# A change to a kernel

A Trainium2 kernel in raw Bass. Each change is traced through the code before it is run; then its result is given, and at the end why.

## The inputs

From the reference program:

~~~python
kernel_name = 'mk_early_fusion_d1_tok_img1024_r4_2feb24'
~~~

The reference program's inputs, by name, type and shape:

~~~text
x: float32 [16, 3, 96, 96]
txt: float32 [16, 77, 256]
L0_tok_W: float32 [256, 768]
L0_tok_b: float32 [256]
L0_tok_cls_token: float32 [1, 1, 256]
L0_tok_pos_embedding: float32 [1, 37, 256]
L0_attn_W_q: float32 [256, 256]
L0_attn_b_q: float32 [256]
L0_attn_W_k: float32 [256, 256]
L0_attn_b_k: float32 [256]
L0_attn_W_v: float32 [256, 256]
L0_attn_b_v: float32 [256]
L0_attn_W_a: float32 [256, 256]
L0_attn_b_a: float32 [256]
L0_ffn_Wr: float32 [256, 8]
L0_ffn_br: float32 [8]
L0_ffn_W1: float32 [8, 256, 512]
L0_ffn_b1: float32 [8, 512]
L0_ffn_W2: float32 [8, 512, 256]
L0_ffn_b2: float32 [8, 256]
~~~

## The kernel

This version passes the check below. Parts that the changes do not touch are left out, as marked.

~~~python
# ... lines 1 to 10 stand in the diff
    B, C, IMG, _ = x.shape
    _, TXT, D = txt.shape
    PATCH = 16
    SIDE = IMG // PATCH
    NP = SIDE * SIDE
    NI = NP + 1
    T = NI + TXT
    PD = tok_w.shape[1]
    KT = PD // P
    KD = D // P
    E, _, H = w_1.shape
    KH = H // P
    GB = 4
    NG = B // GB
# ... lines 25 to 30 stand in the diff
            return ctx.enter_context(nc.sbuf_tensor(name, shape, dt))
        def sem(name):
# ... lines 33 to 88 stand in the diff
        iota_ready = sem("iota_ready")
        consts_ready = sem("consts_ready")
        tokw_in = sem("tokw_in")
        x_in = [sem(f"x_in{c}") for c in range(C)]
        w_in = sem("w_in")
        small_in = sem("small_in")
# ... lines 95 to 100 left out
        tok_mm = sem("tok_mm")
# ... lines 102 to 118 left out
        num_mm = sem("num_mm")
        fin_done = sem("fin_done")
        stats2_done = sem("stats2_done")
        rstd2_done = sem("rstd2_done")
        norm2_done = sem("norm2_done")
        y2T_mm = sem("y2T_mm")
        y2T_done = sem("y2T_done")
        router_mm = sem("router_mm")
        logit_done = sem("logit_done")
# ... lines 128 to 148 stand in the diff
        def _(sp):
            sp.dma_start(tok_w_rows[:], tok_w.rearrange("(m p) d -> p m d", p=P)).then_inc(tokw_in, 16)
            for c in range(C):
                for r in range(SIDE):
                    sp.dma_start(x_rows[r * B:(r + 1) * B, c].rearrange("b y w -> b (y w)"),
# ... lines 154 to 170 stand in the diff
            pool.memset(ident[:], 0.0).then_inc(ident_set, 1)
            pool.memset(causal_f[:], 1.0).then_inc(ident_set, 1)
            pool.wait_ge(ident_set, 2)
            pool.affine_select(out=ident[:], in_=ident[:], compare_op=ALU.not_equal, fill=1.0, base=0,
                               pattern=[[-1, P]], channel_multiplier=1).then_inc(ident_ready, 1)
            pool.affine_select(out=causal_f[:], in_=causal_f[:], compare_op=ALU.is_ge, fill=0.0, base=0,
                               pattern=[[1, T]], channel_multiplier=-1).then_inc(causal_ready, 1)
# ... lines 178 to 188 stand in the diff
                    b = s
                    pool.wait_ge(stats1_done, b + 1)
                    pool.tensor_scalar(rstd1[:, b:b + 1], mv1[:, b, 1:2], LN_EPS, None, ALU.add).then_inc(pool_step, 1)
                    steps += 1
                    pool.wait_ge(pool_step, steps)
                    pool.tensor_tensor(rstd1[:, b:b + 1], rstd1[:, b:b + 1], neg_half[:], ALU.pow).then_inc(rstd1_done, 1)
                if s >= 5 and (s - 5) % GB == 0 and g < NG:
                    pool.wait_ge(proj_done, 6 * g + 6)
                    pool.tensor_scalar(aT[:], aT[:], A_EPS, None, ALU.add).then_inc(a_done, 1)
                    pool.wait_ge(scan_done, g + 1)
                    pool.tensor_tensor(kT[:, g % 2], kT[:, g % 2], gT[:], ALU.mult).then_inc(wk_done, 1)
                if 0 <= s - 9 < B:
                    b = s - 9
                    pool.wait_ge(stats2_done, b + 1)
                    pool.tensor_scalar(rstd2[:, b:b + 1], mv2[:, b, 1:2], LN_EPS, None, ALU.add).then_inc(pool_step, 1)
# ... lines 204 to 209 stand in the diff
                tiles.append((512, tok_wT[:, 2 * n:2 * n + 2, :], None))
            for c in range(C):
                for half in range(2):
                    for w in range(2):
                        k = 2 * c + half
                        tiles.append((W3 * ROWS, patches[:, k, :, :, w * W3:(w + 1) * W3].rearrange("p b r w -> p w r b"), W3))
# ... lines 216 to 224 left out
        def _(act):
            act.dma_start(w_rows[:, 0], w_q.rearrange("(m p) d -> p m d", p=P)).then_inc(w_in, 16)
            act.dma_start(w_rows[:, 1], w_k.rearrange("(m p) d -> p m d", p=P)).then_inc(w_in, 16)
            act.dma_start(w_rows[:, 2], w_a.rearrange("(m p) d -> p m d", p=P)).then_inc(w_in, 16)
            act.dma_start(w_rows[:, 3], w_v.rearrange("(m p) d -> p m d", p=P)).then_inc(w_in, 16)
            act.dma_start(pos_rows[:], pos[0]).then_inc(rows_in, 16)
            act.dma_start(add_rows[1:NI, :], tok_b.rearrange("(a d) -> a d", a=1).to_broadcast([NP, D])).then_inc(rows_in, 16)
            act.dma_start(add_rows[0:1, :], cls_token[0]).then_inc(rows_in, 16)
# ... lines 233 to 256 stand in the diff
                    g, i = b // GB, b % GB
                    act.wait_ge(yT_mm, b + 1)
                    if g >= 2:
                        act.wait_ge(v_mm, GB * (g - 1))
                    nc.scalar.activation(xT[:, g % 2, :, i * T:(i + 1) * T],
                                         bank[1][:, 0:KD * T].rearrange("p (k t) -> p k t", k=KD),
                                         ACT.Copy).then_inc(xT_done, 1)
                    if i == GB - 1:
                        for j in range(6):
                            w, m = j // 2, j % 2
                            act.wait_ge(proj_mm, 6 * g + j + 1)
                            if j == 0 and g >= 2:
                                act.wait_ge(score_mm, GB * (g - 1))
                            if w == 2 and g >= 1:
                                act.wait_ge(scan_done, g)
                            dst = (qT[:, g % 2, m], kT[:, g % 2, m], aT[:, m])[w]
                            nc.scalar.activation(dst, bank[2 + j % 2][:, 0:GT], ACT.Sigmoid if w == 2 else ACT.Relu,
                                                 bias=bias_cols[:, w, m:m + 1]).then_inc(proj_done, 1)
# ... lines 275 to 296 stand in the diff
            def step(ins):
                ins.then_inc(dve_step, 1)
                steps[0] += 1
                dve.wait_ge(dve_step, steps[0])
            dve.wait_ge(rows_in, 48)
            step(nc.vector.tensor_tensor(pos_rows[:], pos_rows[:], add_rows[:], ALU.add))
            dve.wait_ge(causal_ready, 1)
            nc.vector.tensor_copy(causal[:], causal_f[:]).then_inc(dve_step, 1)
            steps[0] += 1
            for c in range(C):
                dve.wait_ge(x_in[c], 16 * SIDE)
                nc.vector.tensor_copy(x_cols[:, c].rearrange("p w y x -> p y w x"),
                                      x_rows[:, c].rearrange("p y (w x) -> p y w x", x=PATCH)).then_inc(x_sorted, 1)
            for n, (width, dst, parts) in enumerate(setup_tiles()):
# ... lines 311 to 325 stand in the diff
                    nc.vector.tensor_tensor(h[0:NI, b, :], bank[0][0:NI, 0:D], pos_rows[:], ALU.add).then_inc(h0_done, 1)
                    dve.wait_ge(h0_done, b + 1)
                    ln_stats(b, mv1, stats1_done, 0)
# ... lines 329 to 360 left out
                if 0 <= s - 9 < B:
# ... lines 362 to 365 left out
                    nc.vector.scalar_tensor_tensor(out=h[:, b, :], in0=bank[6][0:T, 0:D], scalar=den[:, b % 2, 1:2],
                                                   in1=h[:, b, :], op0=ALU.mult, op1=ALU.add).then_inc(fin_done, 1)
                    dve.wait_ge(fin_done, b + 1)
                    ln_stats(b, mv2, stats2_done, 1)
                if 0 <= s - 10 < B:
                    b = s - 10
                    dve.wait_ge(rstd2_done, b + 1)
# ... lines 373 to 417 stand in the diff
            def tile_free(n):
                if n >= 6:
                    m = n - 6
# ... lines 421 to 423 left out
            for t in range(3):
                tile_free(n)
                for k in range(2):
                    for m in range(KD):
                        ins = nc.tensor.transpose(bank[n % 6][:, (2 * k + m) * P:(2 * k + m + 1) * P],
# ... lines 429 to 455 left out
            for i in range(4):
                tile_free(n)
                for k in range(KD):
                    for m in range(KD):
                        ins = nc.tensor.transpose(bank[n % 6][:, (2 * k + m) * P:(2 * k + m + 1) * P],
                                                  w_rows[:, i, m, k * P:(k + 1) * P], ident[:])
                ins.then_inc(turned, 1)
                n += 1
# ... lines 464 to 477 stand in the diff
                if 0 <= s - 2 < B:
                    b = s - 2
                    g = b // GB
# ... lines 481 to 483 left out
                    for k in range(KD):
                        ins = nc.tensor.transpose(bank[1][:, k * T:(k + 1) * T], y[:, b % 2, k * P:(k + 1) * P], ident[0:T, 0:T])
# ... lines 486 to 504 left out
                if 0 <= s - 8 < B:
# ... lines 506 to 511 left out
                    for k in range(KD):
                        ins = nc.tensor.matmul(bank[5][0:T, 0:T], kT[:, g % 2, k, i * T:(i + 1) * T], qT[:, g % 2, k, i * T:(i + 1) * T],
                                               start=(k == 0), stop=(k == KD - 1))
                    ins.then_inc(score_mm, 1)
                if 0 <= s - 9 < B:
                    b = s - 9
                    pe.wait_ge(mask_done, b + 1)
# ... lines 519 to 524 stand in the diff
                    pe.wait_ge(norm2_done, b + 1)
                    if b:
                        pe.wait_ge(y2T_done, b)
                    for k in range(KD):
                        ins = nc.tensor.transpose(bank[7][:, k * T:(k + 1) * T], y2[:, b % 2, k * P:(k + 1) * P], ident[0:T, 0:T])
                    ins.then_inc(y2T_mm, 1)
                if 0 <= s - 12 < B:
# ... lines 532 to 579 stand in the diff
_OUTS = [((16, 114, 256), 'float32')]
def kernel(**inputs):
    import numpy as _np
    import concourse.bacc as _bacc
    from concourse import mybir as _mybir
    from concourse.bass_utils import run_bass_kernel_spmd as _run
# ... lines 586 to 591 left out
    for i, (shape, dtype) in enumerate(_OUTS):
# ... lines 593 to 597 left out
~~~

## The check

Each version is built for the chip and then run in the instruction-level simulator with its race detector on. The run must end, and the outputs must be finite and agree with the reference within bounds. A version can fail by a data race, a semaphore race, a deadlock, NaN or inf, wrong values, a read of memory that it has not written, or a refusal by the build. The simulator fills memory that was never written with NaN and refuses most reads of bytes that still belong to an earlier tile.

## Change 1, to the kernel above

~~~diff
--- before.py
+++ after.py
@@ -1,10 +1,14 @@
 from contextlib import ExitStack
+import numpy as np
 import concourse.bass as bass
 from concourse import mybir
 F32 = mybir.dt.float32
 U32 = mybir.dt.uint32
+BF16 = mybir.dt.bfloat16
+F32R = mybir.dt.float32r
 ALU = mybir.AluOpType
 ACT = mybir.ActivationFunctionType
+AX = mybir.AxisListType
 P = 128
 def fusion_block(nc, x, txt, tok_w, tok_b, cls_token, pos, w_q, b_q, w_k, b_k, w_v, b_v, w_a, b_a,
                  w_r, b_r, w_1, b_1, w_2, b_2, out):
@@ -25,6 +29,11 @@
     GT = GB * T
     ROWS = B * SIDE
     W3 = SIDE // 2
+    CAP = -(-B * T // P)
+    NBLK = E * CAP + 1
+    NT = (2 * B * T - E) // P + E
+    WCH = KD * H
+    NX = 6
     LN_EPS, A_EPS, DEN_EPS = 1e-5, 1e-6, 1e-6
     with ExitStack() as ctx:
         def sb(name, shape, dt=F32):
@@ -33,56 +42,81 @@
             return ctx.enter_context(nc.semaphore(name))
         bank = [ctx.enter_context(nc.psum_tensor(f"bank{i}", [P, 512], F32)) for i in range(8)]
         ident = sb("ident", [P, P])
-        causal = sb("causal", [P, T], U32)
-        causal_f = sb("causal_f", [P, T])
-        iota8 = sb("iota8", [P, E])
-        x_rows = sb("x_rows", [ROWS, C, PATCH, IMG])
-        x_cols = sb("x_cols", [ROWS, C, SIDE, PATCH, PATCH])
-        patches = sb("patches", [P, KT, B, SIDE, SIDE])
-        tok_w_rows = sb("tok_w_rows", [P, KD, PD])
-        tok_wT = sb("tok_wT", [P, KT, D])
-        w_rows = sb("w_rows", [P, 4, KD, D])
-        wT = sb("wT", [P, 4, KD, D])
+        h = sb("h", [T, B, D])
+        dest_f = sb("dest_f", [T, GB, 2])
+        dest = sb("dest", [T, B, 2], U32)
+        payload = sb("payload", [T, B, 2], U32)
+        top8 = sb("top8", [T, B, 8])
+        idx8 = sb("idx8", [T, GB, 8], U32)
+        idx_f = sb("idx_f", [T, GB, 2])
+        gap = sb("gap", [T, B])
+        gate2 = sb("gate2", [T, 2, B])
+        iota8 = sb("iota8", [T, E])
+        region0 = sb("region0", [T, E])
+        before = sb("before", [T, T], BF16)
+        ones_b = sb("ones_b", [T, T], BF16)
+        picked = sb("picked", [T, 2, GB, E])
+        picked_b = sb("picked_b", [T, B, E], BF16)
+        slot_of = sb("slot_of", [T, GB, E])
+        logit = sb("logit", [T, GB, E])
+        tile_no = sb("tile_no", [NT, 1])
+        steps_of = sb("steps_of", [NT, CAP])
+        counts = sb("counts", [NT, E])
+        over = sb("over", [NT, E, CAP])
+        ntiles = sb("ntiles", [NT, E])
+        upto = sb("upto", [NT, E])
+        passed = sb("passed", [NT, 2, E])
+        of_tile = sb("of_tile", [NT, 3])
+        block_u = sb("block_u", [NT, 1], U32)
+        expert_row = sb("expert_row", [1, NT], U32)
+        ids_u = sb("ids_u", [NT, P], U32)
+        ids_f = sb("ids_f", [NT, P])
+        id_col = sb("id_col", [P, NT])
+        wrap = sb("wrap", [P, NT])
+        put_idx = sb("put_idx", [P, NT], U32)
+        get_idx = sb("get_idx", [P, NT], U32)
+        b1_all = sb("b1_all", [P, E, H])
+        b2_all = sb("b2_all", [P, E, D])
+        raw = sb("raw", [P, 2, WCH])
+        gathered = sb("gathered", [P, NX, D])
         bias_cols = sb("bias_cols", [P, 3, KD])
-        bv_all = sb("bv_all", [T, D])
         br_all = sb("br_all", [T, E])
         wr = sb("wr", [P, KD, E])
-        pos_rows = sb("pos_rows", [NI, D])
-        add_rows = sb("add_rows", [NI, D])
-        tokT = sb("tokT", [P, KD, B, NI])
-        h = sb("h", [T, B, D])
         stats = sb("stats", [T, 2, 6])
         mv1 = sb("mv1", [T, B, 2])
         mv2 = sb("mv2", [T, B, 2])
         rstd1 = sb("rstd1", [T, B])
         rstd2 = sb("rstd2", [T, B])
         neg_half = sb("neg_half", [T, 1])
-        y = sb("y", [T, 2, D])
-        y2 = sb("y2", [T, 2, D])
-        xT = sb("xT", [P, 2, KD, GT])
-        qT = sb("qT", [P, 2, KD, GT])
-        kT = sb("kT", [P, 2, KD, GT])
-        aT = sb("aT", [P, KD, GT])
-        gT = sb("gT", [P, KD, GT])
-        zeros = sb("zeros", [P, T])
-        v = sb("v", [T, 2 * GB, D + 1])
-        sT = sb("sT", [T, 2, T])
         den = sb("den", [T, 2, 2])
-        y2T = sb("y2T", [P, KD, B * T])
-        top8 = sb("top8", [T, B, 8])
-        idx8 = sb("idx8", [T, B, 8], U32)
-        logit = sb("logit", [T, 2, E])
-        idx_f = sb("idx_f", [T, B, 2])
-        gap = sb("gap", [T, B])
-        gate2 = sb("gate2", [T, 2, B])
-        onehot = sb("onehot", [T, 2, B, E])
-        gates = sb("gates", [T, B, E])
-        gatesT = sb("gatesT", [E, 2, T])
-        b2_rows = sb("b2_rows", [E, D])
-        b1_cols = sb("b1_cols", [P, E, KH])
-        w1s = sb("w1s", [P, 2, KD, H])
-        w2s = sb("w2s", [P, 2, KH, D])
-        hT = sb("hT", [P, 2, KH, GT])
+        def size(tensors):
+            return sum(mybir.dt.size(dt) * int(np.prod(shape[1:])) for _, shape, dt in tensors)
+        def shared(firsts, thens):
+            assert size(firsts) <= size(thens), (size(firsts), size(thens))
+            with ExitStack() as inner:
+                first = [inner.enter_context(nc.sbuf_tensor(*t)) for t in firsts]
+            return first, [ctx.enter_context(nc.sbuf_tensor(*t)) for t in thens]
+        tokens_only = [("w_rows", [P, 4, KD, D], F32), ("add_rows", [NI, D], F32), ("y", [T, 2, D], F32), ("y2", [T, 2, D], F32),
+                       ("zero_rows", [P, D], F32), ("empty_ids", [NBLK, P], U32), ("causal", [P, T], U32),
+                       ("causal_f", [P, T], F32), ("bv_all", [T, D], F32), ("pos_rows", [NI, D], F32)]
+        experts_only = [("xT_hi", [P, 2, KD, P], F32R), ("xT_lo", [P, 2, KD, P], F32R), ("h_rows", [P, 2, H], F32),
+                        ("hT_hi", [P, 2, KH, P], F32R), ("hT_lo", [P, 2, KH, P], F32R), ("y_rows", [P, 2, D], F32)]
+        (w_rows, add_rows, y, y2, zero_rows, empty_ids, causal, causal_f, bv_all, pos_rows), \
+            (xT_hi, xT_lo, h_rows, hT_hi, hT_lo, y_rows) = shared(tokens_only, experts_only)
+        weights = [("weights", [P, E, 2, 2, WCH], F32R)]
+        patches_only = [("x_rows", [ROWS, C, PATCH, IMG], F32), ("x_cols", [ROWS, C, SIDE, PATCH, PATCH], F32),
+                        ("patches", [P, KT, B, SIDE, SIDE], F32), ("tok_w_rows", [P, KD, PD], F32), ("tok_wT", [P, KT, D], F32)]
+        gap_words = (size(weights) // 2 - size(patches_only)) // 4
+        attention_only = [("wT", [P, 4, KD, D], F32), ("xT", [P, 2, KD, GT], F32), ("qT", [P, 2, KD, GT], F32),
+                          ("kT", [P, 2, KD, GT], F32), ("aT", [P, KD, GT], F32), ("gT", [P, KD, GT], F32),
+                          ("v", [T, 2 * GB, D + 1], F32), ("tokT", [P, KD, B, NI], F32), ("y2T", [P, 2, KD, T], F32),
+                          ("sT", [T, 2, T], F32), ("zeros", [P, T], F32)]
+        (x_rows, x_cols, patches, tok_w_rows, tok_wT, _, wT, xT, qT, kT, aT, gT, v, tokT, y2T, sT, zeros), (w_all,) = shared(
+            patches_only + [("between", [P, gap_words], F32)] + attention_only, weights)
+        back = gathered[0:T, 0:4, :].rearrange("t (i k) d -> t i k d", i=2)
+        x_tok = nc.dram_tensor("x_tok", [B * T + P, D], F32).ap()
+        slot_ids = nc.dram_tensor("slot_ids", [NBLK * P, 1], U32).ap()
+        y_tok = nc.dram_tensor("y_tok", [2 * B * T + P, D], F32).ap()
         ident_set = sem("ident_set")
         ident_ready = sem("ident_ready")
         causal_ready = sem("causal_ready")
@@ -128,21 +162,48 @@
         top_done = sem("top_done")
         gap_done = sem("gap_done")
         gate_sig = sem("gate_sig")
-        gates_done = sem("gates_done")
-        gT_mm = sem("gT_mm")
-        gT_done = sem("gT_done")
-        b2_mm = sem("b2_mm")
-        b2_added = sem("b2_added")
         dve_step = sem("dve_step")
         pool_step = sem("pool_step")
-        w1_in = [sem(f"w1_in{i}") for i in range(2)]
-        w2_in = [sem(f"w2_in{i}") for i in range(2)]
+        zeroed = sem("zeroed")
+        empty_in = sem("empty_in")
+        x_tok_put = [sem(f"x_tok_put{i}") for i in range(2)]
+        bias_in = sem("bias_in")
+        picked_done = sem("picked_done")
+        rank_mm = sem("rank_mm")
+        slot_read = sem("slot_read")
+        dest_done = sem("dest_done")
+        ids_put = sem("ids_put")
+        count_mm = sem("count_mm")
+        block_done = sem("block_done")
+        expert_mm = sem("expert_mm")
+        expert_done = sem("expert_done")
+        ids_in = sem("ids_in")
+        ids_f_done = sem("ids_f_done")
+        ids_mm = sem("ids_mm")
+        idx_done = sem("idx_done")
+        raw_in = [sem(f"raw_in{i}") for i in range(2)]
+        hi_done = sem("hi_done")
+        lo_done = sem("lo_done")
+        got = [sem(f"got{i}") for i in range(2)]
+        put = [sem(f"put{i}") for i in range(2)]
+        tx_mm = sem("tx_mm")
+        xhi_done = sem("xhi_done")
+        xlo_done = sem("xlo_done")
         up_mm = sem("up_mm")
-        up_done = sem("up_done")
+        h_done = sem("h_done")
+        th_mm = sem("th_mm")
+        hhi_done = sem("hhi_done")
+        hlo_done = sem("hlo_done")
         down_mm = sem("down_mm")
-        down_done = sem("down_done")
+        y_done = sem("y_done")
+        back_in = [sem(f"back_in{i}") for i in range(4)]
+        mixed = sem("mixed")
         stored = sem("stored")
-        SLOTS = B + 12
+        SLOTS = B + 13
+        NCH = 2 * E
+        EARLY = NCH // 2
+        def w_part(n, part):
+            return w_all[:, n // 2, part, n % 2, :]
         NSETUP = 3 + C * 2 * 2 + 4
         block = ctx.enter_context(nc.Block())
         @block.sync
@@ -154,17 +215,41 @@
                                  x[:, c, r * PATCH:(r + 1) * PATCH, :].rearrange("b y w -> b (y w)")).then_inc(x_in[c], 16)
             for b in range(B):
                 sp.dma_start(h[NI:T, b, :], txt[b]).then_inc(txt_in, 16)
-            def load_expert(e):
-                sp.dma_start(w1s[:, e % 2], w_1[e].rearrange("(k p) n -> p k n", p=P)).then_inc(w1_in[e % 2], 16)
-                sp.dma_start(w2s[:, e % 2], w_2[e].rearrange("(k p) n -> p k n", p=P)).then_inc(w2_in[e % 2], 16)
-            load_expert(0)
-            load_expert(1)
-            for e in range(2, E):
-                sp.wait_ge(down_mm, (e - 1) * B)
-                load_expert(e)
+            sp.wait_ge(zeroed, 2)
+            sp.dma_start(x_tok[B * T:B * T + P], zero_rows[:]).then_inc(empty_in, 16)
+            sp.dma_start(slot_ids.rearrange("(n p) a -> n (p a)", p=P), empty_ids[:]).then_inc(empty_in, 16)
+            sp.dma_start(b1_all[:], b_1.rearrange("(a e) n -> a e n", a=1).to_broadcast([P, E, H])).then_inc(bias_in, 16)
+            sp.dma_start(b2_all[:], b_2.rearrange("(a e) n -> a e n", a=1).to_broadcast([P, E, D])).then_inc(bias_in, 16)
+            def load_matrix(n):
+                if n >= 2:
+                    sp.wait_ge(lo_done, n - 1)
+                m, w = (w_1, w_2)[n % 2], n // 2
+                sp.dma_start(raw[:, n % 2].rearrange("p (k n) -> p k n", k=(KD, KH)[n % 2]),
+                             m[w].rearrange("(k p) n -> p k n", p=P)).then_inc(raw_in[n % 2], 16)
+            load_matrix(0)
+            load_matrix(1)
+            n = 2
             for b in range(B):
-                sp.wait_ge(down_done, (E - 1) * B + b + 1)
-                sp.dma_start(out[b], h[:, b, :]).then_inc(stored, 16)
+                sp.wait_ge(norm2_done, b + 1)
+                sp.dma_start(x_tok[b * T:(b + 1) * T], y2[:, b % 2]).then_inc(x_tok_put[b % 2], 16)
+                if n < EARLY and b >= 1:
+                    load_matrix(n)
+                    n += 1
+            while n < NCH:
+                load_matrix(n)
+                n += 1
+            for i in range(2):
+                sp.wait_ge(put[i], 16 * (NT // 2))
+            for b in range(B):
+                if b >= 2:
+                    sp.wait_ge(mixed, b - 1)
+                for k in range(2):
+                    sp.dma_start(back[:, b % 2, k], y_tok[(k * B + b) * T:(k * B + b + 1) * T]).then_inc(back_in[2 * (b % 2) + k], 16)
+                if b:
+                    sp.wait_ge(mixed, b)
+                    sp.dma_start(out[b - 1], h[:, b - 1, :]).then_inc(stored, 16)
+            sp.wait_ge(mixed, B)
+            sp.dma_start(out[B - 1], h[:, B - 1, :]).then_inc(stored, 16)
             sp.wait_ge(stored, 16 * B)
         @block.gpsimd
         def _(pool):
@@ -178,11 +263,41 @@
             pool.iota(iota8[:], pattern=[[1, E]], base=0, channel_multiplier=0,
                       allow_small_or_imprecise_dtypes=True).then_inc(iota_ready, 1)
             pool.memset(neg_half[:], -0.5).then_inc(pool_step, 1)
+            pool.memset(zero_rows[:], 0.0).then_inc(zeroed, 1)
+            pool.iota(empty_ids[:], pattern=[[1, P]], base=2 * B * T, channel_multiplier=0).then_inc(zeroed, 1)
             pool.memset(zeros[:], 0.0).then_inc(consts_ready, 1)
             pool.memset(v[:, :, D:D + 1], 1.0).then_inc(consts_ready, 1)
             pool.memset(sT[:], 0.0).then_inc(consts_ready, 1)
             pool.memset(tokT[:, :, :, 0:1], 0.0).then_inc(consts_ready, 1)
-            steps = 1
+            pool.iota(payload[:], pattern=[[T, B], [B * T, 2]], base=0, channel_multiplier=1).then_inc(consts_ready, 1)
+            pool.iota(region0[:], pattern=[[CAP * P, E]], base=0, channel_multiplier=0,
+                      allow_small_or_imprecise_dtypes=True).then_inc(consts_ready, 1)
+            pool.iota(tile_no[:], pattern=[[1, 1]], base=0, channel_multiplier=1,
+                      allow_small_or_imprecise_dtypes=True).then_inc(consts_ready, 1)
+            pool.iota(steps_of[:], pattern=[[P, CAP]], base=0, channel_multiplier=0,
+                      allow_small_or_imprecise_dtypes=True).then_inc(consts_ready, 1)
+            pool.memset(ones_b[:], 1.0).then_inc(consts_ready, 1)
+            pool.memset(before[:], 1.0).then_inc(pool_step, 1)
+            pool.wait_ge(pool_step, 2)
+            pool.affine_select(out=before[:], in_=before[:], compare_op=ALU.is_gt, fill=0.0, base=0,
+                               pattern=[[1, T]], channel_multiplier=-1).then_inc(consts_ready, 1)
+            steps = 2
+            def split(n, with_hi):
+                pool.wait_ge(raw_in[n % 2], 16 * (n // 2 + 1))
+                if with_hi:
+                    pool.tensor_copy(w_part(n, 0), raw[:, n % 2]).then_inc(hi_done, 1)
+                pool.wait_ge(hi_done, n + 1)
+                if n:
+                    pool.wait_ge(lo_done, n)
+                pool.tensor_tensor(w_part(n, 1), raw[:, n % 2], w_part(n, 0).bitcast(F32), ALU.subtract).then_inc(lo_done, 1)
+            def put_ids(g):
+                if g == 0:
+                    pool.wait_ge(empty_in, 32)
+                pool.wait_ge(dest_done, g + 1)
+                for b in range(g * GB, (g + 1) * GB):
+                    for k in range(2):
+                        pool.indirect_dma_start(out=slot_ids, out_offset=bass.IndirectOffsetOnAxis(ap=dest[:, b, k:k + 1], axis=0),
+                                                in_=payload[:, b, k:k + 1], in_offset=None).then_inc(ids_put, 16)
             for s in range(SLOTS):
                 g = (s - 5) // GB
                 if s < B:
@@ -204,6 +319,34 @@
                     steps += 1
                     pool.wait_ge(pool_step, steps)
                     pool.tensor_tensor(rstd2[:, b:b + 1], rstd2[:, b:b + 1], neg_half[:], ALU.pow).then_inc(rstd2_done, 1)
+                if s >= 16 and (s - 16) % GB == 0 and (s - 16) // GB < NG:
+                    put_ids((s - 16) // GB)
+                if 9 <= s < 9 + EARLY:
+                    pool.wait_ge(tok_mm, 4)
+                    split(s - 9, True)
+            pool.wait_ge(ids_put, 16 * 2 * B)
+            pool.wait_ge(block_done, 1)
+            pool.indirect_dma_start(out=ids_u[:], out_offset=None, in_=slot_ids.rearrange("(n p) a -> n (p a)", p=P),
+                                    in_offset=bass.IndirectOffsetOnAxis(ap=block_u[:], axis=0)).then_inc(ids_in, 16)
+            def gather(i):
+                if i >= 2:
+                    pool.wait_ge(got[i % 2], 16 * (i // 2))
+                if i >= NX:
+                    pool.wait_ge(tx_mm, i - NX + 1)
+                pool.indirect_dma_start(out=gathered[:, i % NX, :], out_offset=None, in_=x_tok,
+                                        in_offset=bass.IndirectOffsetOnAxis(ap=get_idx[:, i:i + 1], axis=0)).then_inc(got[i % 2], 16)
+            pool.wait_ge(idx_done, 1)
+            for i in range(2):
+                pool.wait_ge(x_tok_put[i], 8 * B)
+            pool.wait_ge(empty_in, 32)
+            for i in range(NX):
+                gather(i)
+            for i in range(NT):
+                pool.wait_ge(y_done, i + 1)
+                pool.indirect_dma_start(out=y_tok, out_offset=bass.IndirectOffsetOnAxis(ap=put_idx[:, i:i + 1], axis=0),
+                                        in_=y_rows[:, i % 2], in_offset=None).then_inc(put[i % 2], 16)
+                if i + NX < NT:
+                    gather(i + NX)
         def setup_tiles():
             tiles = []
             for n in range(3):
@@ -233,24 +376,22 @@
             with nc.allow_non_contiguous_dma(reason="biases"):
                 for i, bias in enumerate((b_q, b_k, b_a)):
                     act.dma_start(bias_cols[:, i, :], bias.rearrange("(m p) -> p m", p=P)).then_inc(small_in, 16)
-                act.dma_start(b1_cols[:], b_1.rearrange("e (m p) -> p e m", p=P)).then_inc(small_in, 16)
             act.dma_start(bv_all[:], b_v.rearrange("(a d) -> a d", a=1).to_broadcast([T, D])).then_inc(small_in, 16)
             act.dma_start(br_all[:], b_r.rearrange("(a d) -> a d", a=1).to_broadcast([T, E])).then_inc(small_in, 16)
             act.dma_start(wr[:], w_r.rearrange("(k p) e -> p k e", p=P)).then_inc(small_in, 16)
-            act.dma_start(b2_rows[:], b_2).then_inc(small_in, 16)
             for n, (width, dst, parts) in enumerate(setup_tiles()):
                 if n % 2 == 0:
                     act.wait_ge(turned, n + 1)
                     nc.scalar.activation(dst, tile_view(n, width, parts), ACT.Copy).then_inc(moved_act, 1)
                 if n == 2 + 12:
-                    act.wait_ge(consts_ready, 4)
+                    act.wait_ge(consts_ready, 10)
                     for j in range(4):
                         m, half = j // 2, j % 2
                         act.wait_ge(tok_mm, j + 1)
                         nc.scalar.activation(tokT[:, m, half * 8:half * 8 + 8, 1:NI],
                                              bank[6 + j % 2][:, 0:8 * NP].rearrange("p (b n) -> p b n", b=8),
                                              ACT.Copy).then_inc(tok_moved, 1)
-            act.wait_ge(small_in, 16 * 8)
+            act.wait_ge(small_in, 16 * 6)
             for s in range(SLOTS):
                 if 0 <= s - 2 < B:
                     b = s - 2
@@ -275,22 +416,42 @@
                 if 0 <= s - 11 < B:
                     b = s - 11
                     act.wait_ge(y2T_mm, b + 1)
-                    nc.scalar.activation(y2T[:, :, b * T:(b + 1) * T],
+                    if b >= 2:
+                        act.wait_ge(router_mm, b - 1)
+                    nc.scalar.activation(y2T[:, b % 2],
                                          bank[7][:, 0:KD * T].rearrange("p (k t) -> p k t", k=KD),
                                          ACT.Copy).then_inc(y2T_done, 1)
             act.wait_ge(gap_done, 1)
             nc.scalar.activation(gate2[:, 0], gap[:], ACT.Sigmoid).then_inc(gate_sig, 1)
             nc.scalar.activation(gate2[:, 1], gap[:], ACT.Sigmoid, scale=-1.0).then_inc(gate_sig, 1)
-            for e in range(E):
-                for g in range(NG):
-                    u = e * NG + g
-                    for m in range(KH):
-                        n = u * KH + m
-                        act.wait_ge(up_mm, n + 1)
-                        if u >= 2:
-                            act.wait_ge(down_mm, (u - 1) * GB)
-                        nc.scalar.activation(hT[:, u % 2, m], bank[2 + m % 2][:, 0:GT], ACT.Relu,
-                                             bias=b1_cols[:, e, m:m + 1]).then_inc(up_done, 1)
+            for n in range(EARLY, NCH):
+                if n == EARLY:
+                    act.wait_ge(router_mm, B)
+                    act.wait_ge(num_mm, B)
+                act.wait_ge(raw_in[n % 2], 16 * (n // 2 + 1))
+                nc.scalar.activation(w_part(n, 0), raw[:, n % 2], ACT.Copy).then_inc(hi_done, 1)
+            def high_x(i, par, first=False):
+                act.wait_ge(tx_mm, i + 1)
+                if not first:
+                    act.wait_ge(up_mm, i - 1)
+                nc.scalar.activation(xT_hi[:, par], bank[par][:, 0:D].rearrange("p (k t) -> p k t", k=KD), ACT.Copy).then_inc(xhi_done, 1)
+            def high_h(i, par, first=False):
+                act.wait_ge(th_mm, i + 1)
+                if not first:
+                    act.wait_ge(down_mm, i - 1)
+                nc.scalar.activation(hT_hi[:, par], bank[4 + par][:, :].rearrange("p (k t) -> p k t", k=KH), ACT.Relu).then_inc(hhi_done, 1)
+            high_x(0, 0, True)
+            high_x(1, 1, True)
+            high_h(0, 0, True)
+            high_x(2, 0)
+            high_h(1, 1, True)
+            high_x(3, 1)
+            with act.Fori(2, NT - 2, 2) as i:
+                for u in range(2):
+                    high_h(i + u, u)
+                    high_x(i + u + 2, u)
+            high_h(NT - 2, 0)
+            high_h(NT - 1, 1)
         @block.vector
         def _(dve):
             steps = [0]
@@ -311,15 +472,42 @@
                 if n % 2 == 1:
                     dve.wait_ge(turned, n + 1)
                     nc.vector.tensor_copy(dst, tile_view(n, width, parts)).then_inc(moved_dve, 1)
-            dve.wait_ge(small_in, 16 * 8)
+            dve.wait_ge(small_in, 16 * 6)
             dve.wait_ge(iota_ready, 1)
-            dve.wait_ge(consts_ready, 4)
+            dve.wait_ge(consts_ready, 10)
             dve.wait_ge(dve_step, steps[0])
             dve.wait_ge(txt_in, 16 * B)
             def ln_stats(b, mv, done, j):
                 step(nc.vector.bn_stats(stats[:, j], h[:, b, :]))
                 nc.vector.bn_aggr(mv[:, b, :], stats[:, j]).then_inc(done, 1)
-            for s in range(SLOTS + 1):
+            def choose(g):
+                bs = slice(g * GB, (g + 1) * GB)
+                nc.vector.tensor_tensor(logit[:], bank[0][0:T, 256:256 + GB * E].rearrange("t (b e) -> t b e", b=GB),
+                                        br_all[:].rearrange("t (a e) -> t a e", a=1).to_broadcast([T, GB, E]), ALU.add).then_inc(logit_done, 1)
+                dve.wait_ge(logit_done, g + 1)
+                for i in range(GB):
+                    ins = nc.vector.max(top8[:, g * GB + i], logit[:, i])
+                step(ins)
+                for i in range(GB):
+                    ins = nc.vector.max_index(idx8[:, i], top8[:, g * GB + i], logit[:, i])
+                step(ins)
+                step(nc.vector.tensor_copy(idx_f[:], idx8[:, :, 0:2]))
+                for k in range(2):
+                    ins = nc.vector.tensor_tensor(picked[:, k], iota8[:].rearrange("t (a e) -> t a e", a=1).to_broadcast([T, GB, E]),
+                                                  idx_f[:, :, k:k + 1].to_broadcast([T, GB, E]), ALU.is_equal)
+                step(ins)
+                nc.vector.tensor_tensor(picked_b[:, bs], picked[:, 0], picked[:, 1], ALU.add).then_inc(picked_done, 1)
+            def place(g):
+                dve.wait_ge(rank_mm, g + 1)
+                nc.vector.tensor_tensor(slot_of[:], bank[6][0:T, 320:320 + GB * E].rearrange("t (b e) -> t b e", b=GB),
+                                        region0[:].rearrange("t (a e) -> t a e", a=1).to_broadcast([T, GB, E]), ALU.add).then_inc(slot_read, 1)
+                dve.wait_ge(slot_read, g + 1)
+                for k in range(2):
+                    ins = nc.vector.tensor_tensor(picked[:, k], picked[:, k], slot_of[:], ALU.mult)
+                step(ins)
+                step(nc.vector.tensor_reduce(dest_f[:].rearrange("t b k -> t k b"), picked[:], AX.X, ALU.add))
+                nc.vector.tensor_copy(dest[:, g * GB:(g + 1) * GB], dest_f[:]).then_inc(dest_done, 1)
+            for s in range(SLOTS):
                 if s < B:
                     b = s
                     dve.wait_ge(tokens_mm, b + 1)
@@ -373,45 +561,104 @@
                     dve.wait_ge(stats2_done, b + 1)
                     if b >= 2:
                         dve.wait_ge(y2T_mm, b - 1)
+                        dve.wait_ge(x_tok_put[b % 2], 16 * (b // 2))
                     nc.vector.tensor_scalar(y2[:, b % 2], h[:, b, :], mv2[:, b, 0:1], rstd2[:, b:b + 1],
                                             ALU.subtract, ALU.mult).then_inc(norm2_done, 1)
                 if 0 <= s - 12 < B:
                     b = s - 12
                     dve.wait_ge(router_mm, b + 1)
-                    nc.vector.tensor_tensor(logit[:, b % 2], bank[0][0:T, 256:256 + E], br_all[:], ALU.add).then_inc(logit_done, 1)
-                    dve.wait_ge(logit_done, b + 1)
-                    step(nc.vector.max(top8[:, b], logit[:, b % 2]))
-                    nc.vector.max_index(idx8[:, b], top8[:, b], logit[:, b % 2]).then_inc(top_done, 1)
-            dve.wait_ge(top_done, B)
+                    if b % GB == GB - 1:
+                        choose(b // GB)
+                if s >= 16 and (s - 16) % GB == 0 and (s - 16) // GB < NG:
+                    place((s - 16) // GB)
+            dve.wait_ge(count_mm, 1)
+            step(nc.vector.tensor_copy(counts[:], bank[5][0:NT, 0:E]))
+            step(nc.vector.tensor_tensor(over[:], counts[:].rearrange("i (e a) -> i e a", a=1).to_broadcast([NT, E, CAP]),
+                                         steps_of[:].rearrange("i (a j) -> i a j", a=1).to_broadcast([NT, E, CAP]), ALU.is_gt))
+            step(nc.vector.tensor_reduce(ntiles[:], over[:], AX.X, ALU.add))
+            step(nc.vector.tensor_tensor_scan(upto[:], ntiles[:], zeros[0:NT, 0:E], 0.0, ALU.add, ALU.add))
+            step(nc.vector.tensor_scalar(passed[:, 0], upto[:], tile_no[:], None, ALU.is_le))
+            step(nc.vector.tensor_tensor(passed[:, 1], passed[:, 0], ntiles[:], ALU.mult))
+            step(nc.vector.tensor_reduce(of_tile[:, 0:2], passed[:], AX.X, ALU.add))
+            step(nc.vector.tensor_scalar(of_tile[:, 2:3], of_tile[:, 0:1], float(CAP), tile_no[:], ALU.mult, ALU.add))
+            nc.vector.tensor_scalar(block_u[:], of_tile[:, 2:3], of_tile[:, 1:2], float(NBLK - 1), ALU.subtract, ALU.min).then_inc(block_done, 1)
             nc.vector.tensor_tensor(gap[:], top8[:, :, 0], top8[:, :, 1], ALU.subtract).then_inc(gap_done, 1)
-            step(nc.vector.tensor_copy(idx_f[:], idx8[:, :, 0:2]))
-            for j in range(2):
-                ins = nc.vector.tensor_tensor(onehot[:, j], iota8[0:T, :].rearrange("t (a e) -> t a e", a=1).to_broadcast([T, B, E]),
-                                              idx_f[:, :, j:j + 1].to_broadcast([T, B, E]), ALU.is_equal)
-            step(ins)
+            dve.wait_ge(expert_mm, 1)
+            nc.vector.tensor_scalar(expert_row[:], bank[4][0:1, 0:NT], float(E - 1), None, ALU.min).then_inc(expert_done, 1)
+            dve.wait_ge(ids_in, 16)
+            nc.vector.tensor_copy(ids_f[:], ids_u[:]).then_inc(ids_f_done, 1)
+            dve.wait_ge(ids_mm, 1)
+            step(nc.vector.tensor_copy(id_col[:], bank[6][:, 0:NT]))
+            nc.vector.tensor_copy(put_idx[:], id_col[:])
+            step(nc.vector.tensor_scalar(wrap[:], id_col[:], float(B * T), -float(B * T), ALU.is_ge, ALU.mult))
+            nc.vector.tensor_tensor(get_idx[:], id_col[:], wrap[:], ALU.add).then_inc(idx_done, 1)
+            for n in range(EARLY, NCH):
+                dve.wait_ge(hi_done, n + 1)
+                nc.vector.tensor_tensor(w_part(n, 1), raw[:, n % 2], w_part(n, 0).bitcast(F32), ALU.subtract).then_inc(lo_done, 1)
+            dve.wait_ge(bias_in, 32)
+            dve.wait_ge(empty_in, 32)
+            for i in range(2):
+                dve.wait_ge(x_tok_put[i], 8 * B)
+            dve.wait_ge(expert_done, 1)
+            def low_x(i, par):
+                dve.wait_ge(xhi_done, i + 1)
+                nc.vector.tensor_tensor(xT_lo[:, par], bank[par][:, 0:D].rearrange("p (k t) -> p k t", k=KD),
+                                        xT_hi[:, par].bitcast(F32), ALU.subtract).then_inc(xlo_done, 1)
+            def hidden(i, par, e, first=False):
+                dve.wait_ge(up_mm, i + 1)
+                if not first:
+                    dve.wait_ge(th_mm, i - 1)
+                nc.vector.tensor_tensor(h_rows[:, par], bank[2 + par][:, :], b1_all[:, e, :], ALU.add).then_inc(h_done, 1)
+            def low_h(i, par):
+                dve.wait_ge(hhi_done, i + 1)
+                nc.vector.scalar_tensor_tensor(out=hT_lo[:, par], in0=bank[4 + par][:, :].rearrange("p (k t) -> p k t", k=KH), scalar=0.0,
+                                               in1=hT_hi[:, par].bitcast(F32), op0=ALU.max, op1=ALU.subtract).then_inc(hlo_done, 1)
+            def result(i, par, e, first=False, halves=None):
+                dve.wait_ge(down_mm, i + 1)
+                if not first:
+                    dve.wait_ge(put[par], halves)
+                nc.vector.tensor_tensor(y_rows[:, par], bank[6 + par][:, 0:D], b2_all[:, e, :], ALU.add).then_inc(y_done, 1)
+            def expert(i):
+                return dve.value_load(expert_row[0:1, bass.ds(i, 1)], min_val=0, max_val=E - 1)
+            low_x(0, 0)
+            hidden(0, 0, expert(0), True)
+            low_x(1, 1)
+            low_h(0, 0)
+            hidden(1, 1, expert(1), True)
+            low_x(2, 0)
+            low_h(1, 1)
+            hidden(2, 0, expert(2))
+            low_x(3, 1)
+            result(0, 0, expert(0), True)
+            low_h(2, 0)
+            hidden(3, 1, expert(3))
+            low_x(4, 0)
+            result(1, 1, expert(1), True)
+            with dve.Fori(3, NT - 3, 2) as i:
+                for u in range(2):
+                    par = (1 + u) % 2
+                    low_h(i + u, par)
+                    hidden(i + u + 1, 1 - par, expert(i + u + 1))
+                    low_x(i + u + 2, par)
+                    result(i + u - 1, 1 - par, expert(i + u - 1), halves=(i - 1) * 8)
+            for i in range(NT - 3, NT):
+                low_h(i, i % 2)
+                if i + 1 < NT:
+                    hidden(i + 1, (i + 1) % 2, expert(i + 1))
+                if i + 2 < NT:
+                    low_x(i + 2, i % 2)
+                result(i - 1, (i - 1) % 2, expert(i - 1), halves=16 * ((i - 1) // 2))
+            result(NT - 1, (NT - 1) % 2, expert(NT - 1), halves=16 * ((NT - 1) // 2))
             dve.wait_ge(gate_sig, 2)
-            for j in range(2):
-                ins = nc.vector.tensor_tensor(onehot[:, j], onehot[:, j],
-                                              gate2[:, j].rearrange("t (b a) -> t b a", a=1).to_broadcast([T, B, E]), ALU.mult)
-            step(ins)
-            nc.vector.tensor_tensor(gates[:], onehot[:, 0], onehot[:, 1], ALU.add).then_inc(gates_done, 1)
-            dve.wait_ge(gates_done, 1)
             for b in range(B):
-                dve.wait_ge(gT_mm, b + 1)
-                if b >= 2:
-                    dve.wait_ge(b2_mm, b - 1)
-                nc.vector.tensor_copy(gatesT[:, b % 2], bank[0][0:E, 0:T]).then_inc(gT_done, 1)
-                dve.wait_ge(b2_mm, b + 1)
-                nc.vector.tensor_tensor(h[:, b, :], bank[1][0:T, 0:D], h[:, b, :], ALU.add).then_inc(b2_added, 1)
-            dve.wait_ge(b2_added, B)
-            for e in range(E):
-                for b in range(B):
-                    n = e * B + b
-                    dve.wait_ge(down_mm, n + 1)
-                    if e:
-                        dve.wait_ge(down_done, n - B + 1)
-                    nc.vector.scalar_tensor_tensor(out=h[:, b, :], in0=bank[4 + n % 4][0:T, 0:D], scalar=gates[:, b, e:e + 1],
-                                                   in1=h[:, b, :], op0=ALU.mult, op1=ALU.add).then_inc(down_done, 1)
+                for k in range(2):
+                    dve.wait_ge(back_in[2 * (b % 2) + k], 16 * (b // 2 + 1))
+                    ins = nc.vector.scalar_tensor_tensor(out=h[:, b, :], in0=back[:, b % 2, k], scalar=gate2[:, k, b:b + 1],
+                                                         in1=h[:, b, :], op0=ALU.mult, op1=ALU.add)
+                    if k == 0:
+                        step(ins)
+                    else:
+                        ins.then_inc(mixed, 1)
         @block.tensor
         def _(pe):
             pe.wait_ge(ident_ready, 1)
@@ -464,14 +711,12 @@
             pe.wait_ge(moved_act, (NSETUP + 1) // 2)
             pe.wait_ge(moved_dve, NSETUP // 2)
             pe.wait_ge(tok_moved, 4)
-            pe.wait_ge(small_in, 16 * 8)
-            for s in range(SLOTS + 1):
+            pe.wait_ge(small_in, 16 * 6)
+            for s in range(SLOTS):
                 if s < B:
                     b = s
                     if b:
                         pe.wait_ge(h0_done, b)
-                    if b > 12:
-                        pe.wait_ge(logit_done, b - 12)
                     for m in range(KD):
                         ins = nc.tensor.transpose(bank[0][0:NI, m * P:(m + 1) * P], tokT[:, m, b, :], ident[:])
                     ins.then_inc(tokens_mm, 1)
@@ -519,6 +764,8 @@
                     pe.wait_ge(v_done, b + 1)
                     if b:
                         pe.wait_ge(fin_done, b)
+                    if s > 16:
+                        pe.wait_ge(slot_read, (s - 17) // GB + 1)
                     nc.tensor.matmul(bank[6][0:T, 0:D + 1], sT[:, b % 2], v[:, b % (2 * GB), :], start=True, stop=True).then_inc(num_mm, 1)
                 if 0 <= s - 11 < B:
                     b = s - 11
@@ -532,48 +779,83 @@
                     b = s - 12
                     pe.wait_ge(y2T_done, b + 1)
                     pe.wait_ge(h0_done, min(B, b + 13))
-                    if b:
-                        pe.wait_ge(logit_done, b)
+                    if b >= GB:
+                        pe.wait_ge(logit_done, b // GB)
+                    col = 256 + (b % GB) * E
                     for k in range(KD):
-                        ins = nc.tensor.matmul(bank[0][0:T, 256:256 + E], y2T[:, k, b * T:(b + 1) * T], wr[:, k, :],
+                        ins = nc.tensor.matmul(bank[0][0:T, col:col + E], y2T[:, b % 2, k, :], wr[:, k, :],
                                                start=(k == 0), stop=(k == KD - 1))
                     ins.then_inc(router_mm, 1)
-            pe.wait_ge(gates_done, 1)
+                if s >= 16 and (s - 16) % GB == 0 and (s - 16) // GB < NG:
+                    g = (s - 16) // GB
+                    pe.wait_ge(picked_done, g + 1)
+                    pe.wait_ge(fin_done, min(B, s - 8))
+                    for b in range(g * GB, (g + 1) * GB):
+                        col = 320 + (b % GB) * E
+                        for a in range(b + 1):
+                            ins = nc.tensor.matmul(bank[6][0:T, col:col + E], (before if a == b else ones_b)[:], picked_b[:, a, :],
+                                                   start=(a == 0), stop=(a == b))
+                    ins.then_inc(rank_mm, 1)
             for b in range(B):
-                if b:
-                    pe.wait_ge(gT_done, b)
-                nc.tensor.transpose(bank[0][0:E, 0:T], gates[:, b, :], ident[0:T, 0:T]).then_inc(gT_mm, 1)
-                pe.wait_ge(gT_done, b + 1)
-                if b:
-                    pe.wait_ge(b2_added, b)
-                nc.tensor.matmul(bank[1][0:T, 0:D], gatesT[:, b % 2], b2_rows[:], start=True, stop=True).then_inc(b2_mm, 1)
-            def down(e, g):
-                u = e * NG + g
-                pe.wait_ge(up_done, (u + 1) * KH)
-                for i in range(GB):
-                    n = e * B + g * GB + i
-                    if n >= 4:
-                        pe.wait_ge(down_done, n - 3)
+                ins = nc.tensor.matmul(bank[5][0:NT, 0:E], ones_b[:, 0:NT], picked_b[:, b, :], start=(b == 0), stop=(b == B - 1))
+            ins.then_inc(count_mm, 1)
+            pe.wait_ge(block_done, 1)
+            nc.tensor.transpose(bank[4][0:1, 0:NT], of_tile[:, 0:1], ident[0:NT, 0:NT]).then_inc(expert_mm, 1)
+            pe.wait_ge(ids_f_done, 1)
+            pe.wait_ge(slot_read, NG)
+            nc.tensor.transpose(bank[6][:, 0:NT], ids_f[:], ident[0:NT, 0:NT]).then_inc(ids_mm, 1)
+            def turn_x(i, par, got_value, first=False):
+                pe.wait_ge(got[par], got_value)
+                if not first:
+                    pe.wait_ge(xlo_done, i - 1)
+                for k in range(KD):
+                    ins = nc.tensor.transpose(bank[par][:, k * P:(k + 1) * P], rows_of(i)[:, k * P:(k + 1) * P], ident[:])
+                ins.then_inc(tx_mm, 1)
+            PASSES = ((0, 0), (0, 1), (1, 0))
+            def up(i, par, first=False):
+                e = pe.value_load(expert_row[0:1, bass.ds(i, 1)], min_val=0, max_val=E - 1)
+                pe.wait_ge(lo_done, 2 * e + 2)
+                pe.wait_ge(xlo_done, i + 1)
+                if not first:
+                    pe.wait_ge(h_done, i - 1)
+                for n, (a, c) in enumerate(PASSES):
+                    for k in range(KD):
+                        ins = nc.tensor.matmul(bank[2 + par][:, :], (xT_hi, xT_lo)[a][:, par, k, :], w_all[:, e, c, 0, k * H:(k + 1) * H],
+                                               start=(n + k == 0), stop=(n == 2 and k == KD - 1))
+                ins.then_inc(up_mm, 1)
+            def turn_h(i, par, first=False):
+                pe.wait_ge(h_done, i + 1)
+                if not first:
+                    pe.wait_ge(hlo_done, i - 1)
+                for k in range(KH):
+                    ins = nc.tensor.transpose(bank[4 + par][:, k * P:(k + 1) * P], h_rows[:, par, k * P:(k + 1) * P], ident[:])
+                ins.then_inc(th_mm, 1)
+            def down(i, par, first=False):
+                e = pe.value_load(expert_row[0:1, bass.ds(i, 1)], min_val=0, max_val=E - 1)
+                pe.wait_ge(hlo_done, i + 1)
+                if not first:
+                    pe.wait_ge(y_done, i - 1)
+                for n, (a, c) in enumerate(PASSES):
                     for k in range(KH):
-                        ins = nc.tensor.matmul(bank[4 + n % 4][0:T, 0:D], hT[:, u % 2, k, i * T:(i + 1) * T], w2s[:, e % 2, k, :],
-                                               start=(k == 0), stop=(k == KH - 1))
-                    ins.then_inc(down_mm, 1)
-            for u in range(E * NG):
-                e, g = u // NG, u % NG
-                if g == 0:
-                    pe.wait_ge(w1_in[e % 2], 16 * (e // 2 + 1))
-                    pe.wait_ge(w2_in[e % 2], 16 * (e // 2 + 1))
-                for m in range(KH):
-                    n = u * KH + m
-                    if n >= 2:
-                        pe.wait_ge(up_done, n - 1)
-                    for k in range(KD):
-                        ins = nc.tensor.matmul(bank[2 + m % 2][:, 0:GT], w1s[:, e % 2, k, m * P:(m + 1) * P],
-                                               y2T[:, k, g * GT:(g + 1) * GT], start=(k == 0), stop=(k == KD - 1))
-                    ins.then_inc(up_mm, 1)
-                if u:
-                    down((u - 1) // NG, (u - 1) % NG)
-            down(E - 1, NG - 1)
+                        ins = nc.tensor.matmul(bank[6 + par][:, 0:D], (hT_hi, hT_lo)[a][:, par, k, :], w_all[:, e, c, 1, k * D:(k + 1) * D],
+                                               start=(n + k == 0), stop=(n == 2 and k == KH - 1))
+                ins.then_inc(down_mm, 1)
+            def rows_of(i):
+                return gathered[:, i % NX, :]
+            pe.wait_ge(expert_done, 1)
+            pe.wait_ge(idx_done, 1)
+            turn_x(0, 0, 16, True)
+            turn_x(1, 1, 16, True)
+            up(0, 0, True)
+            for i in range(NT):
+                turn_h(i, i % 2, i < 2)
+                if i + 1 < NT:
+                    up(i + 1, (i + 1) % 2, i < 1)
+                if i + 2 < NT:
+                    turn_x(i + 2, i % 2, 16 * (i // 2 + 2))
+                if i:
+                    down(i - 1, (i - 1) % 2, i < 3)
+            down(NT - 1, (NT - 1) % 2)
 _INS = ['x', 'txt', 'L0_tok_W', 'L0_tok_b', 'L0_tok_cls_token', 'L0_tok_pos_embedding', 'L0_attn_W_q', 'L0_attn_b_q',
         'L0_attn_W_k', 'L0_attn_b_k', 'L0_attn_W_v', 'L0_attn_b_v', 'L0_attn_W_a', 'L0_attn_b_a', 'L0_ffn_Wr', 'L0_ffn_br',
         'L0_ffn_W1', 'L0_ffn_b1', 'L0_ffn_W2', 'L0_ffn_b2']
~~~

### Trace

1. Hunks, in order.
- Imports and sizes: CAP, NBLK, NT, WCH, NX.
- Buffers: new SBUF tensors, `shared` overlays (`tokens_only`/`experts_only`, `patches_only`+`attention_only`/`w_all`), DRAM `x_tok`, `slot_ids`, `y_tok`.
- Semaphores: gates/b2/w1/w2 ones removed; zeroed, hi_done, lo_done, got, put and others added; SLOTS=B+13.
- SP: empty rows, biases, `load_matrix`, `x_tok` stores, `back` loads.
- Pool: new iotas, `split`, `put_ids`, `gather`, scatter.
- ACT: six small loads, y2T in two slots, late high parts, `high_x`/`high_h`.
- DVE: `choose`, `place`, block arithmetic, low parts, expert loop, mixing.
- PE: router columns, rank, count, transposes, expert passes.

2. Shapes. B=16, D=256, T=114, C=3 (three tok_wT tiles of two give KT=6). ROWS≤128 with an even SIDE and T=114 fits SIDE=6, W3=3, NI=37, TXT=77. `bank[4 + par][:, :]` split by KH gives KH=4, H=512. With E=16, `w_all` alone would be 256 KiB; `max` into 8 values needs E≥8, so E=8. CAP=15, NBLK=121, NT=3640//128+8=36, even as the loops need. The worst tile count is (3648+8·127)/128=36.4, so 36 suffices.

3. Space.
- `w_all` is 8·4·1024·4=131072.
- patches_only: 18432+18432+13824+6144+6144=62976, so `gap_words`=640, positive.
- attention_only: 8192+3·7296+2·3648+8224+4736+1824+912+456=53528, under 65536.
- tokens_only is 17808 against 18432, so both asserts hold.
- Other large ones: h 16384, b1_all 16384, b2_all 8192, raw 8192, gathered 6144, together 55296. Small ones: about 5476.
- Total 131072+18432+55296+5476=210276, against the roughly 208 KiB (212992) usable in the Trainium skill's SBUF page. About 2.7 KB remain; padding of some fifty small tensors should fit.

4. Does an early weight overwrite live patches? Experts 0 to 3 cover bytes 0 to 65535, exactly patches plus `between`. `split` waits `pool.wait_ge(tok_mm, 4)`. PE's token matmuls follow its transposes of x_cols and tok_w_rows and the moves into patches and tok_wT. That line closes it.

5. Do late weights overwrite live attention data? ACT waits `router_mm, B` and `num_mm, B`, which follow every use of wT, xT, qT, kT, v, sT, y2T and, through scan_done and wk_done, aT and gT. The exception is `zeros[0:NT, 0:E]` in the later scan. It lies inside expert 7, n=14. Load 14 waits `lo_done, 13`, and those low parts come from DVE after the scan. Ordered.

6. Can ACT's `hi_done` for n=8 meet Pool's own wait for n=7? Load 8 needs only lo_done 7, so the copy for n=7 might seem open. Pool's split(7) runs at s=16, before its rstd2 work for b=8 at s=17. ACT's first late copy needs router_mm 16, hence norm2 for b=15, hence Pool past that wait. Closed. DVE's low part 8 likewise comes after Pool's in-order queue has moved far past n=7.

7. Does the Pool/SP interplay deadlock? split(n) sits at s=9+n and needs load n, which SP issues after `norm2_done` n (b=n-1), produced by DVE at s=9+n. Pool has finished the rstd2 of that s before the split. n=2: s=11, b=1, rstd2 from s=10. n=7: s=16, b=6. Load n needs lo_done n-1, done one s earlier. put_ids(0) at s=16 needs place(0), which needs rank at PE s=16, needing picked_done from s=15 and fin_done 8. No cycle.

8. Bank 0: the removed `logit_done` guard on tokens. Tokens end at s=15, ahead of router b=3 in PE's order, and choose(0) reads only after router_mm 4. Router b=4 waits logit_done 1; router b=0 waits h0_done 13. Bank 6: rank at s=16 waits fin_done 8; num at s=17 waits slot_read 1, at s=21 slot_read 2. The last rank at s=28 fits SLOTS=29. Each group is complete before another start flag clears the bank's bits.

9. Counts. consts_ready is incremented ten times and waited at 10; small_in has six DMAs, 96; pool_step reaches 2 with steps=2. x_tok_put: 8 per parity, 128=8·B. ids_put: 32 DMAs, 16·2·B. bias_in and empty_in reach 32. Each got and put gets 18 DMAs, 288=16·(NT//2).

10. Overlay of tokens_only. ACT's hT_hi covers add_rows, y and part of y2. It needs th_mm, after h_done, after DVE waited all x_tok_put and empty_in. DVE's hT_lo and y_rows follow the same waits. xT_hi lies over w_rows, whose last readers are PE transposes before tx_mm. Closed.

11. Expert pipeline. DVE: x0 h0 x1 l0 h1 x2 l1 h2 x3 r0 l2 h3 x4 r1, then the loop i=3..31. At i=3: low_h 3, hidden 4, low_x 5, result 2 with halves 16, then low_h 4, hidden 5, low_x 6, result 3 with 16. At i=17: result 16 with 128=16·8. At i=31: low_x reaches 34; the tail supplies 35. ACT's loop i=2..32 covers high_h 2 to 33 and high_x 4 to 35. PE's i=0 gives th0, up1, tx2; i=1 gives th1, up2, tx3, down0; each wait is met by an earlier item. hidden(i) waits th_mm i-1, turn_x waits xlo_done i-1, down waits y_done i-1: all the tile two before. No cycle, and ACT and DVE reads of a shared bank are ordered by xhi_done or hhi_done. Gather 6 waits tx_mm 1 and follows y_done 1; PE needs it at i=4, after down0.

12. Index arithmetic. payload is T·b+B·T·k+t. An empty id is 2BT+p; subtracting BT gives x_tok row BT+p, filled with zeros. put_idx 2BT+p lies inside y_tok. Tiles past the total give block 120, an all-empty row written by `empty_ids`. Values under 4096 survive fp32 transposes. `before` is 1 for t>t', an exclusive rank. Every slot and every real y_tok row is written before it is read.

13. Are two scatters unordered on the same rows? Puts i and i-1 may overlap, since result i waits only put i-2. Real ids are distinct, but empty slots of adjacent tiles can share dummy rows 2BT+p. The Trainium skill's DMA page gives no order between DMAs without a semaphore wait, so these dummy writes truly are unordered. Nobody reads those rows, so values are safe. Whether the detector compares actual scattered rows on one Pool queue is not settled by the printed lines; this stays open as the main risk.

14. Operands. Every F32R matmul has both operands F32R, produced by converting writes; GpSimd touches only SBUF; DVE takes one PSUM input per instruction. The hi/lo passes omit only low·low. `back` reuses gathered after all puts, hence after every tx_mm. Mixing waits separate back_in semaphores, and stores follow mixed.

15. Forecast: no certain fault remains. The riskiest new access is the overlay of `w_all` on attention data, closed by `act.wait_ge(router_mm, B)` with `num_mm, B` and the lo_done chain for zeros. The residual risks are the dummy-row scatters (a data race) and the tight space. A pass is expected.

Verdict before the run: it passes the check (chance of passing: 70 in 100).

### Result

The version failed with a data race.

~~~text
RaceCondition: Single-core race (core 0)
WRITE(y_tok) without proper synchronization with prior op WRITE(y_tok) that updates put1 to 272, but this WRITE only waited on put1 >= 256. Both are SDMA packets (numbered per (queue, engine) ring, over the whole run, in the order their producers registered them): prior is packet #102 on SWDGE queue 0 (qPoolDynamic) engine 2; current is packet #103 on SWDGE queue 0 (qPoolDynamic) engine 2: same ring (engine 2), but no packet from #102 up to (not including) #103 carries DMB or WB, and a bit on the later packet itself orders nothing before it. Remedy: DMB or WB on the earlier packet (or one betw [cut]
Prior Instruction I-868 :  PL DMACopy out=[dt.float32@y_tok_set:[[256, 3776], [1, 256]]] in=[dt.float32@y_rows_set+256:[[512, 128], [1, 256]], dt.uint32@put_idx_set+33:[[36, 128], [1, 1]], R[Pool_last_index_866]] queue=qPoolDynamic mode=Copy oob_is_err=True cce_op=AluOpType.bypass single_packet=False ant_dge_precooked=False  update:S[put1]+=16
Current Instruction I-872 :  PL DMACopy out=[dt.float32@y_tok_set:[[256, 3776], [1, 256]]] in=[dt.float32@y_rows_set:[[512, 128], [1, 256]], dt.uint32@put_idx_set+34:[[36, 128], [1, 1]], R[Pool_last_index_870]] queue=qPoolDynamic mode=Copy oob_is_err=True cce_op=AluOpType.bypass single_packet=False ant_dge_precooked=False  update:S[put0]+=16
~~~

## Trying a fix

Step 13 names this fault: the prior scatter uses put_idx column 33 and takes put1 to 272, the current uses column 34 after put1 >= 256. The repair must make Pool see scatter i - 1 complete before scatter i, which needs no further y_tok rows.

~~~diff
--- before.py
+++ after.py
@@ -344,4 +344,6 @@
             for i in range(NT):
                 pool.wait_ge(y_done, i + 1)
+                if i:
+                    pool.wait_ge(put[(i - 1) % 2], 16 * ((i - 1) // 2 + 1))
                 pool.indirect_dma_start(out=y_tok, out_offset=bass.IndirectOffsetOnAxis(ap=put_idx[:, i:i + 1], axis=0),
                                         in_=y_rows[:, i % 2], in_offset=None).then_inc(put[i % 2], 16)
~~~

At i = 34 Pool waits put1 >= 272, and at i = 35 put0 >= 288, so every scatter starts after the previous one has landed. Each counted DMA was issued earlier by Pool itself, so no deadlock arises, and the next increment of that semaphore is issued after the wait. No space is added. The remaining risk lies in what the race hid: the loads of y_tok, the mixing and the final values. Chance of passing: 87 in 100.

The patched version passed the check.

The pass confirms that ordering neighbouring scatters ends the race and that nothing it hid fails this check; it was not run on a chip. The patch cures the fault, though neighbours that share no row are ordered too. It gives up the overlap of two scatters in flight, and `gather(i + NX)`, issued behind scatter i, waits as well. The sentence before the run that says what the repair "must" do is too strict. The printed lines show another place to mend: `y_tok` could be P rows longer, and the empty ids in the odd columns of `put_idx` could point to those extra rows. Neighbouring scatters would then share no row, and `result` already waits for scatter i - 2. That variant was not run.

## Why change 1 failed

Two scatters that name one row need a completion wait between them: the Trainium skill's DMA page says that one engine or queue does not order them. `put_idx` copies ids that for empty slots depend only on the partition p, so spare tiles repeat the same rows. Before the change no scatter existed; plain stores wrote disjoint `out[b]`. `back` reads only rows below 2BT, so a chip's results would be unharmed.

The trace in hindsight. The forecast of a pass was wrong, although step 13 reached the fault: "these dummy writes truly are unordered". It excused them with "Nobody reads those rows, so values are safe" and left the detector's view open. The check fails two unordered writes to the same memory, DRAM included, whether or not the bytes are read later.

Step 13 also treated the sharing as only possible. Step 12 had already stated that tiles past the total give block 120, "an all-empty row". Two such neighbours write the same 128 rows. NT=36 is the worst case (36.4 rounded down), so spare tiles were to be expected at the end. Step 11 had shown that the put waits skip a tile. Joining steps 11, 12 and 13 gives the race.

Two smaller slips changed nothing. The small tensors of step 3 sum to 5988 bytes before padding, not 5476, so about 2.2 KB remain. In step 7, `lo_done` n-1 comes from split(n-2), two s before split(n), not one.

To carry over. When padded slots of successive scatters are sent to a dump area, check that the dump rows differ between any two scatters that may be in flight together, or that a completion wait stands between the two. An unordered write to the same DRAM rows fails the race check even if nothing reads them.
